# A change to a kernel

A Trainium2 kernel in raw Bass. Each change is traced through the code before it is run; then its result is given, and at the end why.

## The inputs

From the reference program:

~~~python
kernel_name = 'mk_adj_resnorm_d1_adj_r2_7f86a3'
~~~

The reference program's inputs, by name, type and shape:

~~~text
x: float32 [4096, 128]
adj: float32 [4096, 4096]
L0_gnn_gat_W: float32 [3, 128, 128]
L0_gnn_gat_a: float32 [3, 256, 1]
L0_gnn_edge_Wih: float32 [384, 128]
L0_gnn_edge_Whh: float32 [384, 128]
L0_gnn_edge_bih: float32 [384]
L0_gnn_edge_bhh: float32 [384]
L0_gnn_node_Wih: float32 [384, 128]
L0_gnn_node_Whh: float32 [384, 128]
L0_gnn_node_bih: float32 [384]
L0_gnn_node_bhh: float32 [384]
~~~

## The kernel

This version passes the check below. Parts that the changes do not touch are left out, as marked.

~~~python
import itertools
import numpy as np
from contextlib import ExitStack
import concourse.bass as bass
import concourse.mybir as mybir
P = 128
N = 4096
T = N // P
HEADS = 3
G3 = 3 * P
ALPHA = 0.2
NEG_INF = -9.0e15
EPS = 1e-5
KC = 9
SLOTS = 4 * KC
RND = 5
SEG = N // 4
CAND = 32
GT = 4
NG = T // GT
CH = GT * KC
Q = 32
GP = GT * P
ROW = P + 4
# ... lines 25 to 29 left out
ALU = mybir.AluOpType
ACT = mybir.ActivationFunctionType
AX = mybir.AxisListType
def build(nc, d, out):
    ctx = ExitStack()
    with ctx:
        def sb(name, shape, dt=fp32):
            return ctx.enter_context(nc.sbuf_tensor(name, shape, dt))
        def pb(name, shape, dt=fp32):
            return ctx.enter_context(nc.psum_tensor(name, shape, dt))
        def sem(name):
            return ctx.enter_context(nc.semaphore(name))
        e_dram = nc.dram_tensor("e_rows", (2 * HEADS, N), fp32, kind="Internal").ap()
        table = nc.dram_tensor("table", (N + 1, ROW), fp32, kind="Internal").ap()
        TX = sb("TX", [P, T, ROW])
        X = TX[:, :, 0:P]
        ST = sb("ST", [P, N])
        NST = sb("NST", [P, N])
        E6 = sb("E6", [P, T, 2 * HEADS])
        diag = sb("diag", [P, T])
        W = sb("W", [P, HEADS, P])
        WT = sb("WT", [P, HEADS, P])
        a12 = sb("a12", [P, 2 * HEADS])
        U = sb("U", [P, 4 * HEADS])
# ... lines 54 to 66 left out
        AV = sb("AV", [P, NG, SLOTS])
        MB = sb("MB", [P, NG, 4, SLOTS])
        IDX = sb("IDX", [P, NG, CH])
        TG = sb("TG", [P, NG, CH])
# ... lines 71 to 76 left out
        V = sb("V", [P, GT, CAND])
        I = sb("I", [P, GT, CAND], u32)
        K = sb("K", [P, GT * CAND])
        K0 = sb("K0", [P, GT * CAND])
        Ks = sb("Ks", [P, GT * CAND], u32)
        KK = sb("KK", [P, 2, GT * CAND], u32)
        QK = sb("QK", [P, 2, 2, 4, CAND])
        S = sb("S", [P, 2, 8 * RND])
        Ku = sb("Ku", [P, 2, SLOTS], u32)
        F = sb("F", [P, 4, SLOTS])
        MH = sb("MH", [P, 4, SLOTS])
        QF = sb("QF", [P, 3, GT, KC])
        HS = sb("HS", [P, 2, P])
        EQ = sb("EQ", [P, HEADS, SLOTS])
        ER = sb("ER", [P, 4 * HEADS, SLOTS])
        sm = sb("sm", [P, 3, 4 * HEADS])
        MN = sb("MN", [P, 4, SLOTS])
        WH = sb("WH", [P, HEADS, SLOTS])
        WQ = sb("WQ", [P, GT, KC, HEADS])
# ... lines 96 to 99 left out
        def tick_cell():
            n = next(cells)
            return tick[:, n:n + 1]
        arena = sb("arena", [P, 7 * N + 256])
        def at(start, size):
            assert start + size <= 7 * N + 256
            return arena[:, start:start + size]
        A = [at(r * N, N) for r in range(4)]
# ... lines 108 to 117 left out
        NS = at(at4, HEADS * GP).rearrange("p (h i) -> p h i", h=HEADS)
        SN = at(at4 + HEADS * GP, GP)
        SC1 = [NST[:, k * GP:(k + 1) * GP] for k in range(6)]
        SC2 = [at(at4 + (HEADS + 1 + k) * GP, GP) for k in range(6)]
# ... lines 122 to 126 left out
        gH2 = sb("gH2", [P, 2 * HEADS])
        xg = [sb(f"xg{i}", [P, GP]) for i in range(2)]
        at5 = at4 + (HEADS + 7) * GP
        gs = at(at5, GP)
        yc, *yo = (at(at5 + k * GP, GP).rearrange("p (t f) -> p t f", f=P) for k in (1, 2, 3))
        st6 = sb("st6", [P, GT, 6])
        mv = sb("mv", [P, GT, 2])
        rstd = sb("rstd", [P, GT])
        GR = pb("GR", [P, 4, GP])
        B = [pb(f"B{i}", [P, 4 * P]) for i in range(4)] + [GR[:, 0, :]]
        s_load = sem("s_load")
        s_c = sem("s_c")
        s_cb = sem("s_cb")
        s_u = sem("s_u")
        s_ue = sem("s_ue")
        block = ctx.enter_context(nc.Block())
        g = {k: sem("g_" + k) for k in (
            "ld", "at", "off", "off2", "pm", "mm", "ev", "e", "ed", "eg", "a", "aoff", "ep", "att", "mx",
            "ex", "w", "tr", "cp", "num", "nev", "sup", "sev", "chain")}
        fe, fn, gf = ({k: sem(pre + k) for k in ("gates", "tanh", "pre", "n", "new", "chain")} for pre in ("fe_", "fn_", "gf_"))
        y, gy = ({k: sem(pre + k) for k in ("sum", "tr", "y", "sq", "norm", "out", "chain")} for pre in ("y_", "gy_"))
        s_wsum, s_sn, s_oh2, s_d2a = map(sem, ("s_wsum", "s_sn", "s_oh2", "s_d2a"))
        a_in = [sem(f"a_in{r}") for r in range(4)]
        h_in = [sem(f"h_in{r}") for r in range(2)]
        h2_in = [sem(f"h2_in{r}") for r in range(2)]
        s_max, s_scan, s_chk, s_sel, s_idx, s_mm, s_hev, s_e, s_score, s_zero, s_tab, s_ok, s_okm, s_flag = map(sem, (
            "s_max", "s_scan", "s_chk", "s_sel", "s_idx", "s_mm", "s_hev", "s_e", "s_score", "s_zero", "s_tab", "s_ok", "s_okm", "s_flag"))
        s_half = sem("s_half")
        x_in = [sem(f"x_in{i}") for i in range(2)]
        gx_in = sem("gx_in")
        s_oh = sem("s_oh")
        s_d1 = sem("s_d1")
        s_carry = sem("s_carry")
        s_pool = sem("s_pool")
        s_pidx, s_soft, s_ex, s_d2, s_num, s_ns, s_sup = map(sem, (
            "s_pidx", "s_soft", "s_ex", "s_d2", "s_num", "s_ns", "s_sup"))
        LOADS = 16 * 14
        def arrived_x(eng, n, par):
            eng.wait_ge(x_in[par], (n - par) * 8 + 16)
        def arrived(eng, G, par):
            eng.wait_ge(h2_in[par], (G - par) * (8 * CH) + 16 * CH)
        def gates(pe, s, n, k, src, x):
            pe.wait_ge(s["pre"], n + 1)
            for b in range(2):
                nc.tensor.matmul(GR[:, b, :], Wi[:, k, b * P:(b + 1) * P], src, start=True, stop=False)
                nc.tensor.matmul(GR[:, b, :], Wh[:, k, b * P:(b + 1) * P], x, start=False, stop=True)
            nc.tensor.matmul(GR[:, 2, :], Wi[:, k, 2 * P:], src, start=True, stop=True)
            nc.tensor.matmul(GR[:, 3, :], Wh[:, k, 2 * P:], x, start=True, stop=True).then_inc(s["gates"], 1)
        def gates_act(act, s, n, k, sc, for_pool=False):
            act.wait_ge(s["gates"], n + 1)
            act.wait_ge(s["new"], n + 1)
            nc.scalar.activation(sc[0], GR[:, 0, :], ACT.Tanh, scale=0.5, bias=gb[:, k, 0:1])
            last = nc.scalar.activation(sc[1], GR[:, 1, :], ACT.Tanh, scale=0.5, bias=gb[:, k, 1:2])
            if for_pool:
                last.then_inc(s["chain"], 1)
                act.wait_ge(s["chain"], n + 1)
                nc.scalar.activation(sc[1], sc[1], ACT.Identity, scale=0.5, bias=half[:, 0:1])
                nc.scalar.activation(sc[3], GR[:, 2, :], ACT.Identity, bias=gb[:, k, 2:3])
            nc.scalar.activation(sc[2], GR[:, 3, :], ACT.Identity, scale=0.5, bias=gb[:, k, 3:4]).then_inc(s["tanh"], 1)
        def cand_act(act, s, n, k, sc, for_pool=False):
            act.wait_ge(s["pre"], n + 2)
            if for_pool:
                nc.scalar.activation(sc[5], sc[4], ACT.Tanh).then_inc(s["n"], 1)
            else:
                nc.scalar.activation(sc[5], sc[4], ACT.Tanh, bias=gb[:, k, 2:3]).then_inc(s["n"], 1)
        def cand_dve(dve, s, n, sc):
            dve.wait_ge(s["tanh"], n + 1)
            nc.vector.scalar_tensor_tensor(sc[4], sc[0], 1.0, sc[2], ALU.add, ALU.mult).then_inc(s["chain"], 1)
            dve.wait_ge(s["chain"], 3 * n + 1)
            nc.vector.tensor_tensor(sc[4], sc[4], GR[:, 2, :], ALU.add).then_inc(s["pre"], 1)
        def new_dve(dve, s, n, sc, x, dest):
            dve.wait_ge(s["n"], n + 1)
            nc.vector.tensor_tensor(sc[4], x, sc[5], ALU.subtract).then_inc(s["chain"], 1)
            dve.wait_ge(s["chain"], 3 * n + 2)
            nc.vector.scalar_tensor_tensor(sc[4], sc[1], 1.0, sc[4], ALU.add, ALU.mult).then_inc(s["chain"], 1)
            dve.wait_ge(s["chain"], 3 * n + 3)
            nc.vector.scalar_tensor_tensor(dest, sc[4], 0.5, sc[5], ALU.mult, ALU.add).then_inc(s["new"], 1)
        def sum_dve(dve, s, n, G, node, made):
            dve.wait_ge(*made)
            nc.vector.tensor_tensor(gs, node, ST[:, bass.ds(G * GP, GP)], ALU.add).then_inc(s["sum"], 1)
        def back_pe(pe, s, n):
            pe.wait_ge(s["sum"], n + 1)
            pe.wait_ge(s["y"], n + 1)
            for r in range(GT):
                last = nc.tensor.transpose(B[3][:, r * P:(r + 1) * P], gs[:, r * P:(r + 1) * P], ident[:, :])
            last.then_inc(s["tr"], 1)
        def y_dve(dve, s, n, G):
            dve.wait_ge(s["tr"], n + 1)
            dve.wait_ge(s["norm"], n + 1)
            for r in range(GT):
                last = nc.vector.scalar_tensor_tensor(yc[:, r, :], B[3][:, r * P:(r + 1) * P], diag[:, bass.ds(G * GT + r, 1)],
                                                      TX[:, bass.ds(G * GT + r, 1), 0:P].rearrange("p a f -> p (a f)"), ALU.mult, ALU.add)
            last.then_inc(s["chain"], 1)
            dve.wait_ge(s["chain"], 3 * n + 1)
            nc.vector.memset(tick_cell(), 0.0)
            for r in range(GT):
                last = nc.vector.bn_stats(st6[:, r, :], yc[:, r, :])
            last.then_inc(s["chain"], 1)
            dve.wait_ge(s["chain"], 3 * n + 2)
            nc.vector.memset(tick_cell(), 0.0)
            for r in range(GT):
                last = nc.vector.bn_aggr(mv[:, r, :], st6[:, r, :])
            last.then_inc(s["y"], 1)
        def dev_act(act, s, n):
            act.wait_ge(s["y"], n + 2)
            nc.scalar.activation(rstd[:, :], mv[:, :, 1], ACT.Sqrt, bias=eps[:, 0:1]).then_inc(s["sq"], 1)
        def norm_dve(dve, s, n, par):
            dve.wait_ge(s["sq"], n + 1)
            nc.vector.reciprocal(rstd[:, :], rstd[:, :]).then_inc(s["chain"], 1)
            dve.wait_ge(s["chain"], 3 * n + 3)
            dve.wait_ge(s["out"], 16 * n + 16)
            for r in range(GT):
                last = nc.vector.tensor_scalar(yo[par][:, r, :], yc[:, r, :], mv[:, r, 0:1], rstd[:, r:r + 1], ALU.subtract, ALU.mult)
            last.then_inc(s["norm"], 1)
        def store(sp, s, n, par):
            sp.wait_ge(s["norm"], n + 2)
            sp.dma_start(out.rearrange("(t p) f -> p t f", p=P)[:, bass.ds(n * GT, GT), :], yo[par]).then_inc(s["out"], 16)
        def rest(eng, run):
            eng.wait_ge(s_flag, 1)
            with eng.If(eng.value_load(flag[0:1, 0:1], min_val=0, max_val=1) > 0):
                run()
        @block.sync
        def _(sp):
            with nc.allow_non_contiguous_dma(reason="small"):
                sp.dma_start(TX[:, :, 0:P], d["x1"][1:N + 1, :].rearrange("(t p) f -> p t f", p=P)).then_inc(s_load, 16)
                sp.dma_start(iota[:, :], d["iota"]).then_inc(s_load, 16)
# ... lines 253 to 264 left out
            def load_adj(G):
                for r in range(GT):
                    t = G * GT + r
                    sp.wait_ge(s_scan, t + 1)
                    sp.wait_ge(s_chk, t + 1)
                    sp.dma_start(A[r], d["adj"][bass.ds(t * P, P), :]).then_inc(a_in[r], 16)
            def load_x(G, par, done):
                sp.wait_ge(done, G + 1)
                sp.dma_start(xg[par][:, :], d["xT"][:, bass.ds(G * GP, GP)]).then_inc(x_in[par], 16)
            load_adj(0)
            with sp.Fori(0, NG // 2 - 1) as it:
                for u in range(2):
                    load_adj(it * 2 + 1 + u)
                    load_x(it * 2 + u, u, fe["new"])
            load_adj(NG - 1)
            load_x(NG - 2, 0, fe["new"])
            load_x(NG - 1, 1, fe["new"])
            sp.wait_ge(s_zero, 1)
            sp.dma_start(table[0:1, :], zrow[0:1, :]).then_inc(s_tab, 16)
            sp.wait_ge(s_score, 1)
            for k in range(4):
                sp.dma_start(table[1 + k * 8 * P:1 + (k + 1) * 8 * P, :].rearrange("(t p) f -> p t f", p=P), TX[:, k * 8:(k + 1) * 8, :]).then_inc(s_tab, 16)
            sp.wait_ge(fe["new"], NG + 2)
            load_x(0, 0, fn["new"])
            with sp.Fori(0, NG // 2 - 1) as it:
                for u in range(2):
                    load_x(it * 2 + 1 + u, 1 - u, fn["new"])
                    store(sp, y, it * 2 + u, u)
            load_x(NG - 1, 1, fn["new"])
            store(sp, y, NG - 2, 0)
            store(sp, y, NG - 1, 1)
            sp.wait_ge(y["out"], 16 * (NG + 2))
            def general():
                sp.dma_start(off, d["off"]).then_inc(g["ld"], 16)
                adjT = d["adjT"].rearrange("(j p) i -> p j i", p=P)
                with sp.Fori(0, T) as t:
                    sp.wait_ge(g["mm"], t + 1)
                    sp.dma_start(gA[:, :].rearrange("p (j i) -> p j i", i=P), adjT[:, :, bass.ds(t * P, P)]).then_inc(g["at"], 16)
                sp.wait_ge(g["ed"], T + 1)
                with nc.allow_non_contiguous_dma(reason="the scores as rows"):
                    for k in range(2 * HEADS):
                        sp.dma_start(e_dram[k, :].rearrange("(t p) -> p t", p=P), E6[:, :, k]).then_inc(g["eg"], 16)
                sp.wait_ge(g["eg"], 16 * 2 * HEADS)
                with sp.Fori(0, T) as t:
                    sp.wait_ge(g["w"], t * HEADS + 1)
                    sp.dma_start(gA[:, :], d["adj"][bass.ds(t * P, P), :]).then_inc(g["a"], 16)
                    for h in range(HEADS):
                        sp.wait_ge(g["att"], t * HEADS + h + 1)
                        sp.dma_start(gEp[:, :], e_dram[h:h + 1, :].to_broadcast([P, N])).then_inc(g["ep"], 16)
                        sp.dma_start(gEm[:, :], e_dram[HEADS + h:HEADS + h + 1, :].to_broadcast([P, N])).then_inc(g["ep"], 16)
                with sp.Fori(0, NG) as G:
                    sp.wait_ge(gf["new"], G * 2 + 1)
                    sp.dma_start(xg[0][:, :], d["xT"][:, bass.ds(G * GP, GP)]).then_inc(gx_in, 16)
                    store(sp, gy, G, 0)
                sp.wait_ge(gy["out"], 16 * (NG + 1))
            rest(sp, general)
        @block.gpsimd
        def _(pool):
            nc.gpsimd.memset(ones[:, :], 1.0).then_inc(s_c, 1)
            nc.gpsimd.memset(eps[:, :], EPS).then_inc(s_c, 1)
            nc.gpsimd.memset(half[:, :], 0.5).then_inc(s_c, 1)
            pool.sem_inc(fe["pre"], 1)
            pool.sem_inc(fe["new"], 2)
            nc.gpsimd.memset(TX[:, :, P:], 0.0).then_inc(s_c, 1)
            nc.gpsimd.memset(ptick[:, :], 0.0).then_inc(s_carry, 1)
# ... lines 330 to 332 left out
            def carry(n):
                pool.wait_ge(s_carry, n + 1)
                nc.gpsimd.tensor_tensor(ptick[0:1, 1:2], ptick[0:1, 0:1], ptick[0:1, 0:1], ALU.add).then_inc(s_carry, 1)
            def tt(o, a, b, op, s):
                return nc.gpsimd.tensor_tensor(o, a, b, op).then_inc(s, 1)
            def cand_pool(n):
                pool.wait_ge(fe["tanh"], n + 1)
                tt(SC1[4], SC1[0], SC1[2], ALU.mult, s_pool)
                pool.wait_ge(s_pool, n * 4 + 1)
                tt(SC1[4], SC1[4], SC1[2], ALU.add, s_pool)
                pool.wait_ge(s_pool, n * 4 + 2)
                tt(SC1[4], SC1[4], SC1[3], ALU.add, fe["pre"])
            def new_pool(n, par):
                pool.wait_ge(fe["n"], n + 1)
                tt(SC1[4], xg[par][:, :], SC1[5], ALU.subtract, s_pool)
                pool.wait_ge(s_pool, n * 4 + 3)
                tt(SC1[4], SC1[4], SC1[1], ALU.mult, s_pool)
                pool.wait_ge(s_pool, n * 4 + 4)
                tt(ST[:, bass.ds(n * GP, GP)], SC1[4], SC1[5], ALU.add, fe["new"])
# ... lines 352 to 371 left out
            pool.wait_ge(s_mm, T + 8)
            with pool.Fori(0, NG // 2) as it:
                for par in range(2):
                    pool.wait_ge(s_num, it * 2 * GT + par * GT + 4)
# ... lines 376 to 379 left out
                    for n in range(CH):
                        pool.indirect_dma_start(HG2[par][:, n, :], None, table, bass.IndirectOffsetOnAxis(idx[par][:, n:n + 1], axis=0),
                                                bounds_check=last_row, oob_is_err=False).then_inc(h2_in[par], 16)
        @block.vector
        def _(dve):
            dve.sem_inc(g["w"], 1)
            dve.sem_inc(g["att"], 1)
            for s in (y, gy):
                dve.sem_inc(s["y"], 1)
                dve.sem_inc(s["norm"], 1)
            for s in (fn, gf):
                dve.sem_inc(s["pre"], 1)
            dve.sem_inc(fn["new"], 2)
            dve.sem_inc(gf["new"], 1)
            dve.sem_inc(y["out"], 32)
            dve.sem_inc(gy["out"], 16)
            dve.sem_inc(s_scan, 4)
            dve.sem_inc(g["ed"], 1)
            dve.wait_ge(s_load, LOADS)
            for k in range(2):
                nc.vector.tensor_tensor(gb[:, k, 0:2], bT[:, 2 * k, 0:2], bT[:, 2 * k + 1, 0:2], ALU.add).then_inc(s_cb, 1)
                nc.vector.tensor_copy(gb[:, k, 2:3], bT[:, 2 * k, 2:3]).then_inc(s_cb, 1)
                nc.vector.tensor_scalar(gb[:, k, 3:4], bT[:, 2 * k + 1, 2:3], 0.5, None, ALU.mult).then_inc(s_cb, 1)
            dve.wait_ge(s_cb, 6)
            nc.vector.tensor_scalar(gb[:, :, 0:2], gb[:, :, 0:2], 0.5, None, ALU.mult).then_inc(s_cb, 1)
            dve.wait_ge(s_u, 1)
            for k, o in ((0, 0), (3, 3), (6, 3), (9, 0)):
                last = nc.vector.tensor_copy(U[:, k:k + 3], B[2][:, o:o + 3])
            last.then_inc(s_ue, 1)
            def chain(sem, base):
                count = [0]
                def done(ins, wait=True):
                    ins.then_inc(sem, 1)
                    count[0] += 1
                    if wait:
                        dve.wait_ge(sem, base + count[0])
                return done, count
            def carry():
                nc.vector.memset(tick_cell(), 0.0)
            SEL = 65
            def select(it, par):
                G = it * 2 + par
# ... lines 422 to 432 left out
                KF = KK[:, :, :].bitcast(fp32)
# ... lines 434 to 498 left out
            dve.wait_ge(s_chk, T + 4)
            done, count = chain(s_ok, 0)
            done(nc.vector.tensor_reduce(chk[:, 0:1], MB[:, :, :, :].rearrange("p a b s -> p (a b s)"), AX.X, ALU.add), False)
            done(nc.vector.tensor_scalar(E6[:, :, 0], diag[:, :], 0.0, None, ALU.is_gt))
            done(nc.vector.tensor_tensor(E6[:, :, 1], sgn[:, :, 0], E6[:, :, 0], ALU.subtract))
            done(nc.vector.tensor_reduce(chk[:, 1:2], E6[:, :, 1], AX.X, ALU.add), False)
            done(nc.vector.tensor_reduce(chk[:, 3:4], sgn[:, :, 1], AX.X, ALU.add))
            nc.vector.tensor_tensor(chk[:, 2:3], chk[:, 1:2], chk[:, 0:1], ALU.subtract).then_inc(s_okm, 1)
            dve.wait_ge(s_okm, 2)
            done(nc.vector.tensor_scalar(chk[0:1, 4:5], B[3][0:1, 0:1], 0.0, None, ALU.not_equal))
            nc.vector.scalar_tensor_tensor(flag[0:1, 0:1], B[3][0:1, 1:2], 0.0, chk[0:1, 4:5], ALU.not_equal, ALU.max).then_inc(s_flag, 1)
            dve.wait_ge(s_e, T)
            EB = B[2][:, 0:T * HEADS].rearrange("p (t h) -> p t h", h=HEADS)
            done(nc.vector.tensor_scalar(E6[:, :, 0:HEADS], EB, ALPHA, None, ALU.mult))
            nc.vector.tensor_tensor(TX[:, :, P:P + HEADS], E6[:, :, 0:HEADS], EB, ALU.max).then_inc(s_score, 1)
            dve.wait_ge(s_score, 1)
            SOFT = 43
            def softmax(G, par):
                done, count = chain(s_soft, G * SOFT)
                arrived(dve, G, par)
                H = HG2[par].rearrange("p (t k) f -> p t k f", k=KC)
                B4 = lambda x: x[:, :, :].rearrange("p (b h) s -> p b h s", h=HEADS)
                for q in range(4):
                    for t in range(GT):
                        o = EQ[Q * t:Q * (t + 1), :, :].rearrange("p h (k q) -> p k h q", q=4)[:, :, :, q]
                        done(nc.vector.tensor_copy(o, H[Q * q:Q * (q + 1), t, :, P:P + HEADS]), q == 3 and t == GT - 1)
                mb = MB[:, bass.ds(G, 1), :, :].rearrange("p a b s -> p (a b) s")
                each_head = lambda x: x.unsqueeze(2).to_broadcast([P, 4, HEADS, SLOTS])
                each_row = lambda x: x.unsqueeze(1).to_broadcast([P, 4, HEADS, SLOTS])
                done(nc.vector.tensor_scalar(MN[:, :, :], mb, 1.0, -NEG_INF, ALU.subtract, ALU.mult), False)
                done(nc.vector.tensor_tensor(B4(ER), each_row(EQ[:, :, :]), each_head(mb), ALU.mult))
                done(nc.vector.tensor_tensor(B4(ER), B4(ER), each_head(MN[:, :, :]), ALU.add))
                done(nc.vector.tensor_reduce(sm[:, 0, :], ER[:, :, :], AX.X, ALU.max))
                nc.vector.tensor_tensor(ER[:, :, :], ER[:, :, :], sm[:, 0, :].unsqueeze(2).to_broadcast([P, 4 * HEADS, SLOTS]), ALU.subtract).then_inc(s_ex, 1)
                done(nc.vector.tensor_copy(tgt[:, :], TG[:, bass.ds(G, 1), :].rearrange("p a c -> p (a c)")), False)
                dve.wait_ge(s_ex, 2 * G + 2)
                done(nc.vector.tensor_reduce(sm[:, 1, :], ER[:, :, :], AX.X, ALU.add))
                done(nc.vector.tensor_tensor(B4(ER), B4(ER), each_head(mb), ALU.mult), False)
                done(nc.vector.reciprocal(sm[:, 2, :], sm[:, 1, :]))
                done(nc.vector.tensor_tensor(ER[:, :, :], ER[:, :, :], sm[:, 2, :].unsqueeze(2).to_broadcast([P, 4 * HEADS, SLOTS]), ALU.mult))
                done(nc.vector.tensor_reduce(WH[:, :, :], B4(ER).rearrange("p b h s -> p h s b"), AX.X, ALU.add))
                av = AV[:, bass.ds(G, 1), :].to_broadcast([P, HEADS, SLOTS])
                done(nc.vector.tensor_tensor(WH[:, :, :], WH[:, :, :], av, ALU.mult))
                for q in range(4):
                    for t in range(GT):
                        i_ = WH[Q * t:Q * (t + 1), :, :].rearrange("p h (k q) -> p k h q", q=4)[:, :, :, q]
                        done(nc.vector.tensor_copy(WQ[Q * q:Q * (q + 1), t, :, :], i_), q == 3 and t == GT - 1)
                assert count[0] == SOFT, count[0]
            def spread(t, r):
                dve.wait_ge(s_num, t + 7)
                of = tgt[:, r * KC:(r + 1) * KC].unsqueeze(2).to_broadcast([P, KC, P])
                nc.vector.tensor_tensor(OH2[r % 2], iota[:, :].unsqueeze(1).to_broadcast([P, KC, P]), of, ALU.is_equal).then_inc(s_oh2, 1)
                dve.wait_ge(s_oh2, t + 1)
                nc.vector.tensor_tensor(D2[r % 2][:, :, 0, :], OH2[r % 2], WQ[:, r, :, 0:1].to_broadcast([P, KC, P]), ALU.mult).then_inc(s_d2, 1)
            def step(G, par, last):
                m = G - 1
                softmax(G, par)
                if last:
                    cand_dve(dve, fn, m, SC2)
                spread(G * GT, 0)
                if last:
                    new_dve(dve, fn, m, SC2, xg[1 - par][:, :], gs)
                    sum_dve(dve, y, m, m, gs, (fn["new"], m + 3))
                spread(G * GT + 1, 1)
                spread(G * GT + 2, 2)
                if last:
                    y_dve(dve, y, m, m)
                spread(G * GT + 3, 3)
                if last:
                    norm_dve(dve, y, m, 1 - par)
            dve.wait_ge(fe["new"], NG + 2)
            step(0, 0, False)
            with dve.Fori(0, NG // 2 - 1) as it:
                step(it * 2 + 1, 1, True)
                step(it * 2 + 2, 0, True)
            step(NG - 1, 1, True)
            cand_dve(dve, fn, NG - 1, SC2)
            new_dve(dve, fn, NG - 1, SC2, xg[1][:, :], gs)
            sum_dve(dve, y, NG - 1, NG - 1, gs, (fn["new"], NG + 2))
            y_dve(dve, y, NG - 1, NG - 1)
            norm_dve(dve, y, NG - 1, 1)
            def general():
                dve.wait_ge(y["out"], 16 * (NG + 2))
                dve.wait_ge(g["ld"], 16)
                with dve.Fori(0, T) as t:
                    dve.wait_ge(g["at"], 16 * (t + 1))
                    blk = gA[:, bass.ds(t * P, P)]
                    nc.vector.tensor_tensor(blk, blk, off, ALU.mult).then_inc(g["off"], 1)
                    dve.wait_ge(g["off"], t + 1)
                    nc.vector.tensor_scalar(gB[:, :], gA[:, :], 0.0, None, ALU.is_gt)
                    nc.vector.tensor_scalar(gC[:, :], gA[:, :], 0.0, None, ALU.is_lt).then_inc(g["pm"], 1)
                    dve.wait_ge(g["e"], t + 1)
                    nc.vector.tensor_scalar(gH2[:, :], B[4][:, 0:6], ALPHA, None, ALU.mult).then_inc(g["off2"], 1)
                    dve.wait_ge(g["off2"], t + 1)
                    nc.vector.tensor_tensor(E6[:, bass.ds(t, 1), :].rearrange("p a f -> p (a f)"), B[4][:, 0:6], gH2[:, :], ALU.max).then_inc(g["ed"], 1)
                with dve.Fori(0, T) as t:
                    dve.wait_ge(g["a"], 16 * (t + 1))
                    blk = gA[:, bass.ds(t * P, P)]
                    nc.vector.tensor_tensor(blk, blk, off, ALU.mult).then_inc(g["aoff"], 1)
                    dve.wait_ge(g["aoff"], t + 1)
                    for h in range(HEADS):
                        i = t * HEADS + h
                        c = [0]
                        def link(ins):
                            ins.then_inc(g["chain"], 1)
                            c[0] += 1
                            dve.wait_ge(g["chain"], i * 5 + c[0])
                        dve.wait_ge(g["ep"], 32 * (i + 1))
                        dve.wait_ge(g["tr"], 8 * i + 1)
                        link(nc.vector.scalar_tensor_tensor(gB[:, :], gA[:, :], 0.0, gEp[:, :], ALU.is_gt, ALU.mult))
                        link(nc.vector.scalar_tensor_tensor(gC[:, :], gA[:, :], 0.0, gEm[:, :], ALU.is_lt, ALU.mult))
                        nc.vector.tensor_tensor(gB[:, :], gB[:, :], gC[:, :], ALU.add).then_inc(g["att"], 1)
                        dve.wait_ge(g["att"], i + 2)
                        link(nc.vector.tensor_scalar(gC[:, :], gA[:, :], 0.0, NEG_INF, ALU.is_equal, ALU.mult))
                        link(nc.vector.tensor_tensor(gB[:, :], gB[:, :], gC[:, :], ALU.add))
                        nc.vector.tensor_reduce(gmx[:, 1:2], gB[:, :], AX.X, ALU.max, negate=True).then_inc(g["mx"], 1)
                        dve.wait_ge(g["ex"], i + 1)
                        link(nc.vector.reciprocal(gmx[:, 3:4], gmx[:, 2:3]))
                        nc.vector.scalar_tensor_tensor(gB[:, :], gB[:, :], gmx[:, 3:4], gA[:, :], ALU.mult, ALU.mult).then_inc(g["w"], 1)
                with dve.Fori(0, NG) as G:
                    cand_dve(dve, gf, G * 2, SC2)
                    dve.wait_ge(gx_in, 16 * (G + 1))
                    new_dve(dve, gf, G * 2, SC2, xg[0][:, :], ST[:, bass.ds(G * GP, GP)])
                    cand_dve(dve, gf, G * 2 + 1, SC2)
                    new_dve(dve, gf, G * 2 + 1, SC2, xg[0][:, :], gs)
                    sum_dve(dve, gy, G, G, gs, (gf["new"], G * 2 + 3))
                    y_dve(dve, gy, G, G)
                    norm_dve(dve, gy, G, 0)
            rest(dve, general)
        @block.scalar
        def _(act):
            act.sem_inc(g["ev"], 1)
            act.sem_inc(g["cp"], 1)
            act.sem_inc(g["nev"], 1)
            act.sem_inc(g["sev"], 1)
            act.sem_inc(s_chk, 4)
            act.sem_inc(s_hev, 2)
            act.sem_inc(s_ns, 2)
            def count_signs(t, r):
                act.wait_ge(s_chk, t + 4)
                nc.scalar.activation(junk, A[r], ACT.Sign, accum_out=sgn[:, bass.ds(t, 1), 0:1].rearrange("p a b -> p (a b)")).then_inc(s_half, 1)
                act.wait_ge(s_half, t + 1)
                nc.scalar.activation(junk, A[r], ACT.Relu, scale=-1.0, accum_out=sgn[:, bass.ds(t, 1), 1:2].rearrange("p a b -> p (a b)")).then_inc(s_chk, 1)
            def weigh(G, par):
                for r in range(GT):
                    act.wait_ge(s_oh, G * GT + r + 1)
                    for c in range(KC):
                        last = nc.scalar.activation(D1[r][:, c, 0, :], D1[r][:, c, 1, :], ACT.Copy, scale=vQ[par][:, r * KC + c:r * KC + c + 1])
                    last.then_inc(s_d1, 1)
            def evict(t, r):
                act.wait_ge(s_mm, t + 9)
                nc.scalar.activation(ST[:, bass.ds(t * P, P)], B[r % 2][:, 0:P], ACT.Copy)
                nc.scalar.activation(HS[:, r % 2, :], B[r % 2][:, P:2 * P], ACT.Copy).then_inc(s_hev, 1)
            def step1(G, par, edge, ahead):
                weigh(G, par)
                if edge:
                    gates_act(act, fe, G - 1, 0, SC1, True)
                for r in range(GT):
                    t = G * GT + r
                    if ahead:
                        act.wait_ge(a_in[r], 16 * (G + 2))
                        count_signs(t + GT, r)
                    evict(t, r)
                    if edge and r == 0:
                        cand_act(act, fe, G - 1, 0, SC1, True)
            for r in range(GT):
                act.wait_ge(a_in[r], 16)
# ... lines 666 to 668 left out
            step1(0, 0, False, True)
            with act.Fori(0, NG // 2 - 1) as it:
                step1(it * 2 + 1, 1, True, True)
                step1(it * 2 + 2, 0, True, True)
            step1(NG - 1, 1, True, False)
            gates_act(act, fe, NG - 1, 0, SC1, True)
            cand_act(act, fe, NG - 1, 0, SC1, True)
            def spread(t, r):
                act.wait_ge(s_oh2, t + 1)
                for c in range(KC):
                    for h in range(1, HEADS):
                        last = nc.scalar.activation(D2[r % 2][:, c, h, :], OH2[r % 2][:, c, :], ACT.Copy, scale=WQ[:, r, c, h:h + 1])
                last.then_inc(s_d2a, 1)
            def evict2(t, r):
                act.wait_ge(s_num, t + 9)
                nc.scalar.activation(NS[:, :, r * P:(r + 1) * P], B[r % 2][:, 0:G3].rearrange("p (h i) -> p h i", h=HEADS), ACT.Copy).then_inc(s_ns, 1)
            def mean_heads(G):
                act.wait_ge(s_wsum, G + 1)
                nc.scalar.activation(SN, B[2][:, :], ACT.Copy, scale=1.0 / HEADS).then_inc(s_sn, 1)
            def step2(G, last):
                m = G - 1
                if last:
                    mean_heads(m)
                act.wait_ge(s_ex, 2 * G + 1)
                nc.scalar.activation(ER[:, :, :], ER[:, :, :], ACT.Exp).then_inc(s_ex, 1)
                if last:
                    gates_act(act, fn, m, 1, SC2)
                t = G * GT
                spread(t, 0)
                if last:
                    cand_act(act, fn, m, 1, SC2)
                spread(t + 1, 1)
                evict2(t, 0)
                spread(t + 2, 2)
                evict2(t + 1, 1)
                if last:
                    dev_act(act, y, m)
                spread(t + 3, 3)
                evict2(t + 2, 2)
                evict2(t + 3, 3)
            step2(0, False)
            with act.Fori(0, NG // 2 - 1) as it:
                step2(it * 2 + 1, True)
                step2(it * 2 + 2, True)
            step2(NG - 1, True)
            mean_heads(NG - 1)
            gates_act(act, fn, NG - 1, 1, SC2)
            cand_act(act, fn, NG - 1, 1, SC2)
            dev_act(act, y, NG - 1)
            def general():
                with act.Fori(0, T) as t:
                    act.wait_ge(g["mm"], t + 2)
                    nc.scalar.activation(ST[:, bass.ds(t * P, P)], B[0][:, 0:P], ACT.Copy)
                    nc.scalar.activation(gH[:, :], B[0][:, P:G3], ACT.Copy).then_inc(g["ev"], 1)
                with act.Fori(0, T) as t:
                    for h in range(HEADS):
                        i = t * HEADS + h
                        act.wait_ge(g["mx"], i + 1)
                        nc.scalar.activation(gB[:, :], gB[:, :], ACT.Exp, bias=gmx[:, 1:2], accum_out=gmx[:, 2:3]).then_inc(g["ex"], 1)
                        for q in range(8):
                            act.wait_ge(g["tr"], 8 * i + q + 2)
                            nc.scalar.activation(gW[:, q * 512:(q + 1) * 512], B[q % 2][:, :], ACT.Copy).then_inc(g["cp"], 1)
                        act.wait_ge(g["num"], i + 1)
                        nc.scalar.activation(gN[:, h, :], B[2][:, 0:P], ACT.Copy).then_inc(g["nev"], 1)
                    act.wait_ge(g["sup"], t + 1)
                    nc.scalar.activation(NST[:, bass.ds(t * P, P)], B[3][:, 0:P], ACT.Copy, scale=1.0 / HEADS).then_inc(g["sev"], 1)
                with act.Fori(0, NG) as G:
                    for k in range(2):
                        gates_act(act, gf, G * 2 + k, k, SC2)
                        cand_act(act, gf, G * 2 + k, k, SC2)
                    dev_act(act, gy, G)
            rest(act, general)
        @block.tensor
        def _(pe):
# ... lines 743 to 745 left out
            pe.sem_inc(g["tr"], 1)
# ... lines 747 to 753 left out
            def edge_gates(G, par):
                pe.wait_ge(s_hev, G * GT + GT + 2)
                arrived_x(pe, G, par)
                gates(pe, fe, G, 0, ST[:, bass.ds(G * GP, GP)], xg[par][:, :])
# ... lines 758 to 770 left out
            sums(0, 0, False)
            with pe.Fori(0, NG // 2 - 1) as it:
                sums(it * 2 + 1, 1, True)
                sums(it * 2 + 2, 0, True)
# ... lines 775 to 778 left out
            def heads(t, r, rows):
                pe.wait_ge(s_d2, t + 1)
                pe.wait_ge(s_d2a, t + 1)
                pe.wait_ge(s_ns, t + 1)
                for c in range(KC):
                    last = nc.tensor.matmul(B[r % 2][:, 0:G3], rows(r, c), D2[r % 2][:, c, :, :].rearrange("p h i -> p (h i)"), start=(c == 0), stop=(c == KC - 1))
                last.then_inc(s_num, 1)
            def node(G, par):
                pe.wait_ge(s_ns, G * GT + GT + 2)
                for h in range(HEADS):
                    last = nc.tensor.matmul(B[2][:, :], W[:, h, :], NS[:, h, :], start=(h == 0), stop=(h == HEADS - 1))
                last.then_inc(s_wsum, 1)
                pe.wait_ge(s_sn, G + 1)
                arrived_x(pe, G + NG, par)
                gates(pe, fn, G, 1, SN, xg[par][:, :])
            def step(G, par, last):
                if last:
                    node(G - 1, 1 - par)
                rows = lambda r, c: HG2[par][:, r * KC + c, 0:P]
                t = G * GT
                heads(t, 0, rows)
                heads(t + 1, 1, rows)
                if last:
                    back_pe(pe, y, G - 1)
                heads(t + 2, 2, rows)
                heads(t + 3, 3, rows)
            pe.wait_ge(s_score, 1)
            pe.wait_ge(fe["pre"], NG + 1)
            step(0, 0, False)
            with pe.Fori(0, NG // 2 - 1) as it:
                step(it * 2 + 1, 1, True)
                step(it * 2 + 2, 0, True)
            step(NG - 1, 1, True)
            node(NG - 1, 1)
            back_pe(pe, y, NG - 1)
            def general():
                pe.wait_ge(g["ld"], 16)
                with pe.Fori(0, T) as t:
                    pe.wait_ge(g["pm"], t + 1)
                    pe.wait_ge(g["ev"], t + 1)
                    for k, src in enumerate((gA, gB, gC)):
                        for j in range(T):
                            last = nc.tensor.matmul(B[0][:, k * P:(k + 1) * P], X[:, j, :], src[:, j * P:(j + 1) * P], start=(j == 0), stop=(j == T - 1))
                    last.then_inc(g["mm"], 1)
                    pe.wait_ge(g["ev"], t + 2)
                    pe.wait_ge(g["ed"], t + 1)
                    nc.tensor.matmul(B[4][:, 0:6], gH[:, 0:P], U[:, 0:6], start=True, stop=False)
                    nc.tensor.matmul(B[4][:, 0:6], gH[:, P:], U[:, 6:12], start=False, stop=True).then_inc(g["e"], 1)
                with pe.Fori(0, T) as t:
                    for h in range(HEADS):
                        i = t * HEADS + h
                        pe.wait_ge(g["w"], i + 2)
                        for q in range(8):
                            if q < 2:
                                pe.wait_ge(g["cp"], 8 * i + 1)
                            else:
                                pe.wait_ge(g["cp"], 8 * i + q)
                            for j in range(4):
                                last = nc.tensor.transpose(B[q % 2][:, j * P:(j + 1) * P], gB[:, (4 * q + j) * P:(4 * q + j + 1) * P], ident[:, :])
                            last.then_inc(g["tr"], 1)
                        pe.wait_ge(g["cp"], 8 * i + 8 + 1)
                        pe.wait_ge(g["nev"], i + 1)
                        for j in range(T):
                            last = nc.tensor.matmul(B[2][:, 0:P], X[:, j, :], gW[:, j * P:(j + 1) * P], start=(j == 0), stop=(j == T - 1))
                        last.then_inc(g["num"], 1)
                    pe.wait_ge(g["nev"], (t + 1) * HEADS + 1)
                    pe.wait_ge(g["sev"], t + 1)
                    for h in range(HEADS):
                        last = nc.tensor.matmul(B[3][:, 0:P], W[:, h, :], gN[:, h, :], start=(h == 0), stop=(h == HEADS - 1))
                    last.then_inc(g["sup"], 1)
                with pe.Fori(0, NG) as G:
                    pe.wait_ge(g["sev"], T + 1)
                    pe.wait_ge(gx_in, 16 * (G + 1))
                    for k, src in enumerate((ST, NST)):
                        gates(pe, gf, G * 2 + k, k, src[:, bass.ds(G * GP, GP)], xg[0][:, :])
                    back_pe(pe, gy, G)
            rest(pe, general)
def kernel(x, adj, L0_gnn_gat_W, L0_gnn_gat_a, L0_gnn_edge_Wih, L0_gnn_edge_Whh, L0_gnn_edge_bih, L0_gnn_edge_bhh,
# ... lines 857 to 864 left out
    arrays = {
# ... lines 866 to 872 left out
        "iota": np.tile(np.arange(P, dtype=np.float32), (P, 1)),
        "rq": quad % Q,
        "bounds": np.tile(np.stack([np.arange(4), np.arange(1, 5)]).astype(np.float32) * N, (P, 1, 1)),
        "seg1": np.tile(np.repeat(np.arange(4, dtype=np.float32) * SEG + 1, 8), (P, GT)) + quad // Q * N,
# ... lines 877 to 879 left out
    d = {k: nc.dram_tensor("in_" + k, v.shape, mybir.dt.from_np(v.dtype), kind="ExternalInput").ap() for k, v in arrays.items()}
    out = nc.dram_tensor("out", (N, P), fp32, kind="ExternalOutput").ap()
# ... lines 882 to 885 left out
~~~

## The check

Each version is built for the chip and then run in the instruction-level simulator with its race detector on. The run must end, and the outputs must be finite and agree with the reference within bounds. A version can fail by a data race, a semaphore race, a deadlock, NaN or inf, wrong values, a read of memory that it has not written, or a refusal by the build. The simulator fills memory that was never written with NaN and refuses most reads of bytes that still belong to an earlier tile.

## Change 1, to the kernel above

~~~diff
--- before.py
+++ after.py
@@ -144,7 +144,7 @@
             "ld", "at", "off", "off2", "pm", "mm", "ev", "e", "ed", "eg", "a", "aoff", "ep", "att", "mx",
             "ex", "w", "tr", "cp", "num", "nev", "sup", "sev", "chain")}
         fe, fn, gf = ({k: sem(pre + k) for k in ("gates", "tanh", "pre", "n", "new", "chain")} for pre in ("fe_", "fn_", "gf_"))
-        y, gy = ({k: sem(pre + k) for k in ("sum", "tr", "y", "sq", "norm", "out", "chain")} for pre in ("y_", "gy_"))
+        y, gy = ({k: sem(pre + k) for k in ("sum", "tr", "y", "sq", "norm", "out0", "out1", "chain")} for pre in ("y_", "gy_"))
         s_wsum, s_sn, s_oh2, s_d2a = map(sem, ("s_wsum", "s_sn", "s_oh2", "s_d2a"))
         a_in = [sem(f"a_in{r}") for r in range(4)]
         h_in = [sem(f"h_in{r}") for r in range(2)]
@@ -230,17 +230,17 @@
         def dev_act(act, s, n):
             act.wait_ge(s["y"], n + 2)
             nc.scalar.activation(rstd[:, :], mv[:, :, 1], ACT.Sqrt, bias=eps[:, 0:1]).then_inc(s["sq"], 1)
-        def norm_dve(dve, s, n, par):
+        def norm_dve(dve, s, n, par, stored):
             dve.wait_ge(s["sq"], n + 1)
             nc.vector.reciprocal(rstd[:, :], rstd[:, :]).then_inc(s["chain"], 1)
             dve.wait_ge(s["chain"], 3 * n + 3)
-            dve.wait_ge(s["out"], 16 * n + 16)
+            dve.wait_ge(s[f"out{par}"], 16 * (stored + 1))
             for r in range(GT):
                 last = nc.vector.tensor_scalar(yo[par][:, r, :], yc[:, r, :], mv[:, r, 0:1], rstd[:, r:r + 1], ALU.subtract, ALU.mult)
             last.then_inc(s["norm"], 1)
         def store(sp, s, n, par):
             sp.wait_ge(s["norm"], n + 2)
-            sp.dma_start(out.rearrange("(t p) f -> p t f", p=P)[:, bass.ds(n * GT, GT), :], yo[par]).then_inc(s["out"], 16)
+            sp.dma_start(out.rearrange("(t p) f -> p t f", p=P)[:, bass.ds(n * GT, GT), :], yo[par]).then_inc(s[f"out{par}"], 16)
         def rest(eng, run):
             eng.wait_ge(s_flag, 1)
             with eng.If(eng.value_load(flag[0:1, 0:1], min_val=0, max_val=1) > 0):
@@ -286,14 +286,15 @@
                 sp.dma_start(table[1 + k * 8 * P:1 + (k + 1) * 8 * P, :].rearrange("(t p) f -> p t f", p=P), TX[:, k * 8:(k + 1) * 8, :]).then_inc(s_tab, 16)
             sp.wait_ge(fe["new"], NG + 2)
             load_x(0, 0, fn["new"])
-            with sp.Fori(0, NG // 2 - 1) as it:
+            load_x(1, 1, fn["new"])
+            with sp.Fori(1, NG // 2) as it:
                 for u in range(2):
-                    load_x(it * 2 + 1 + u, 1 - u, fn["new"])
-                    store(sp, y, it * 2 + u, u)
-            load_x(NG - 1, 1, fn["new"])
+                    load_x(it * 2 + u, u, fn["new"])
+                    store(sp, y, it * 2 + u - 2, u)
             store(sp, y, NG - 2, 0)
             store(sp, y, NG - 1, 1)
-            sp.wait_ge(y["out"], 16 * (NG + 2))
+            for k in range(2):
+                sp.wait_ge(y[f"out{k}"], 16 * (NG // 2 + 1))
             def general():
                 sp.dma_start(off, d["off"]).then_inc(g["ld"], 16)
                 adjT = d["adjT"].rearrange("(j p) i -> p j i", p=P)
@@ -316,7 +317,7 @@
                     sp.wait_ge(gf["new"], G * 2 + 1)
                     sp.dma_start(xg[0][:, :], d["xT"][:, bass.ds(G * GP, GP)]).then_inc(gx_in, 16)
                     store(sp, gy, G, 0)
-                sp.wait_ge(gy["out"], 16 * (NG + 1))
+                sp.wait_ge(gy["out0"], 16 * (NG + 1))
             rest(sp, general)
         @block.gpsimd
         def _(pool):
@@ -391,8 +392,9 @@
                 dve.sem_inc(s["pre"], 1)
             dve.sem_inc(fn["new"], 2)
             dve.sem_inc(gf["new"], 1)
-            dve.sem_inc(y["out"], 32)
-            dve.sem_inc(gy["out"], 16)
+            dve.sem_inc(y["out0"], 16)
+            dve.sem_inc(y["out1"], 16)
+            dve.sem_inc(gy["out0"], 16)
             dve.sem_inc(s_scan, 4)
             dve.sem_inc(g["ed"], 1)
             dve.wait_ge(s_load, LOADS)
@@ -513,7 +515,7 @@
             nc.vector.tensor_tensor(TX[:, :, P:P + HEADS], E6[:, :, 0:HEADS], EB, ALU.max).then_inc(s_score, 1)
             dve.wait_ge(s_score, 1)
             SOFT = 43
-            def softmax(G, par):
+            def softmax(G, par, between):
                 done, count = chain(s_soft, G * SOFT)
                 arrived(dve, G, par)
                 H = HG2[par].rearrange("p (t k) f -> p t k f", k=KC)
@@ -531,6 +533,7 @@
                 done(nc.vector.tensor_reduce(sm[:, 0, :], ER[:, :, :], AX.X, ALU.max))
                 nc.vector.tensor_tensor(ER[:, :, :], ER[:, :, :], sm[:, 0, :].unsqueeze(2).to_broadcast([P, 4 * HEADS, SLOTS]), ALU.subtract).then_inc(s_ex, 1)
                 done(nc.vector.tensor_copy(tgt[:, :], TG[:, bass.ds(G, 1), :].rearrange("p a c -> p (a c)")), False)
+                between()
                 dve.wait_ge(s_ex, 2 * G + 2)
                 done(nc.vector.tensor_reduce(sm[:, 1, :], ER[:, :, :], AX.X, ALU.add))
                 done(nc.vector.tensor_tensor(B4(ER), B4(ER), each_head(mb), ALU.mult), False)
@@ -550,35 +553,35 @@
                 nc.vector.tensor_tensor(OH2[r % 2], iota[:, :].unsqueeze(1).to_broadcast([P, KC, P]), of, ALU.is_equal).then_inc(s_oh2, 1)
                 dve.wait_ge(s_oh2, t + 1)
                 nc.vector.tensor_tensor(D2[r % 2][:, :, 0, :], OH2[r % 2], WQ[:, r, :, 0:1].to_broadcast([P, KC, P]), ALU.mult).then_inc(s_d2, 1)
-            def step(G, par, last):
-                m = G - 1
-                softmax(G, par)
-                if last:
-                    cand_dve(dve, fn, m, SC2)
+            def finish(m, par, before):
+                y_dve(dve, y, m, m)
+                norm_dve(dve, y, m, par, before)
+            def new_and_sum(m, par):
+                new_dve(dve, fn, m, SC2, xg[par][:, :], gs)
+                sum_dve(dve, y, m, m, gs, (fn["new"], m + 3))
+            def step(G, par, node, done, before=0):
+                softmax(G, par, lambda: finish(G - 2, par, before) if done else None)
                 spread(G * GT, 0)
-                if last:
-                    new_dve(dve, fn, m, SC2, xg[1 - par][:, :], gs)
-                    sum_dve(dve, y, m, m, gs, (fn["new"], m + 3))
                 spread(G * GT + 1, 1)
                 spread(G * GT + 2, 2)
-                if last:
-                    y_dve(dve, y, m, m)
+                if node:
+                    cand_dve(dve, fn, G - 1, SC2)
                 spread(G * GT + 3, 3)
-                if last:
-                    norm_dve(dve, y, m, 1 - par)
+                if node:
+                    new_and_sum(G - 1, 1 - par)
             dve.wait_ge(fe["new"], NG + 2)
-            step(0, 0, False)
-            with dve.Fori(0, NG // 2 - 1) as it:
-                step(it * 2 + 1, 1, True)
-                step(it * 2 + 2, 0, True)
-            step(NG - 1, 1, True)
+            step(0, 0, False, False)
+            step(1, 1, True, False)
+            with dve.Fori(1, NG // 2) as it:
+                step(it * 2, 0, True, True, it - 1)
+                step(it * 2 + 1, 1, True, True, it - 1)
+            finish(NG - 2, 0, NG // 2 - 1)
             cand_dve(dve, fn, NG - 1, SC2)
-            new_dve(dve, fn, NG - 1, SC2, xg[1][:, :], gs)
-            sum_dve(dve, y, NG - 1, NG - 1, gs, (fn["new"], NG + 2))
-            y_dve(dve, y, NG - 1, NG - 1)
-            norm_dve(dve, y, NG - 1, 1)
+            new_and_sum(NG - 1, 1)
+            finish(NG - 1, 1, NG // 2 - 1)
             def general():
-                dve.wait_ge(y["out"], 16 * (NG + 2))
+                for k in range(2):
+                    dve.wait_ge(y[f"out{k}"], 16 * (NG // 2 + 1))
                 dve.wait_ge(g["ld"], 16)
                 with dve.Fori(0, T) as t:
                     dve.wait_ge(g["at"], 16 * (t + 1))
@@ -623,7 +626,7 @@
                     new_dve(dve, gf, G * 2 + 1, SC2, xg[0][:, :], gs)
                     sum_dve(dve, gy, G, G, gs, (gf["new"], G * 2 + 3))
                     y_dve(dve, gy, G, G)
-                    norm_dve(dve, gy, G, 0)
+                    norm_dve(dve, gy, G, 0, G)
             rest(dve, general)
         @block.scalar
         def _(act):
@@ -685,33 +688,36 @@
             def mean_heads(G):
                 act.wait_ge(s_wsum, G + 1)
                 nc.scalar.activation(SN, B[2][:, :], ACT.Copy, scale=1.0 / HEADS).then_inc(s_sn, 1)
-            def step2(G, last):
+            def step2(G, node, done):
                 m = G - 1
-                if last:
-                    mean_heads(m)
+                t = G * GT
                 act.wait_ge(s_ex, 2 * G + 1)
                 nc.scalar.activation(ER[:, :, :], ER[:, :, :], ACT.Exp).then_inc(s_ex, 1)
-                if last:
-                    gates_act(act, fn, m, 1, SC2)
-                t = G * GT
+                if node:
+                    evict2(t - 1, 3)
+                if done:
+                    dev_act(act, y, G - 2)
                 spread(t, 0)
-                if last:
-                    cand_act(act, fn, m, 1, SC2)
+                if node:
+                    mean_heads(m)
                 spread(t + 1, 1)
                 evict2(t, 0)
                 spread(t + 2, 2)
+                if node:
+                    gates_act(act, fn, m, 1, SC2)
                 evict2(t + 1, 1)
-                if last:
-                    dev_act(act, y, m)
                 spread(t + 3, 3)
+                if node:
+                    cand_act(act, fn, m, 1, SC2)
                 evict2(t + 2, 2)
-                evict2(t + 3, 3)
-            step2(0, False)
-            with act.Fori(0, NG // 2 - 1) as it:
-                step2(it * 2 + 1, True)
-                step2(it * 2 + 2, True)
-            step2(NG - 1, True)
+            step2(0, False, False)
+            step2(1, True, False)
+            with act.Fori(1, NG // 2) as it:
+                step2(it * 2, True, True)
+                step2(it * 2 + 1, True, True)
+            evict2(T - 1, 3)
             mean_heads(NG - 1)
+            dev_act(act, y, NG - 2)
             gates_act(act, fn, NG - 1, 1, SC2)
             cand_act(act, fn, NG - 1, 1, SC2)
             dev_act(act, y, NG - 1)
@@ -783,25 +789,28 @@
                 for c in range(KC):
                     last = nc.tensor.matmul(B[r % 2][:, 0:G3], rows(r, c), D2[r % 2][:, c, :, :].rearrange("p h i -> p (h i)"), start=(c == 0), stop=(c == KC - 1))
                 last.then_inc(s_num, 1)
-            def node(G, par):
+            def times_w(G):
                 pe.wait_ge(s_ns, G * GT + GT + 2)
                 for h in range(HEADS):
                     last = nc.tensor.matmul(B[2][:, :], W[:, h, :], NS[:, h, :], start=(h == 0), stop=(h == HEADS - 1))
                 last.then_inc(s_wsum, 1)
+            def node_gates(G, par):
                 pe.wait_ge(s_sn, G + 1)
                 arrived_x(pe, G + NG, par)
                 gates(pe, fn, G, 1, SN, xg[par][:, :])
-            def step(G, par, last):
-                if last:
-                    node(G - 1, 1 - par)
+            def step(G, par, node):
                 rows = lambda r, c: HG2[par][:, r * KC + c, 0:P]
                 t = G * GT
                 heads(t, 0, rows)
+                if node:
+                    times_w(G - 1)
                 heads(t + 1, 1, rows)
-                if last:
-                    back_pe(pe, y, G - 1)
+                if node:
+                    node_gates(G - 1, 1 - par)
                 heads(t + 2, 2, rows)
                 heads(t + 3, 3, rows)
+                if node:
+                    back_pe(pe, y, G - 1)
             pe.wait_ge(s_score, 1)
             pe.wait_ge(fe["pre"], NG + 1)
             step(0, 0, False)
@@ -809,7 +818,8 @@
                 step(it * 2 + 1, 1, True)
                 step(it * 2 + 2, 0, True)
             step(NG - 1, 1, True)
-            node(NG - 1, 1)
+            times_w(NG - 1)
+            node_gates(NG - 1, 1)
             back_pe(pe, y, NG - 1)
             def general():
                 pe.wait_ge(g["ld"], 16)
~~~

### Trace

1. The diff, in order.
- `y`/`gy`: semaphore `out` becomes `out0`, `out1`.
- `norm_dve` waits `out{par}` at `16 * (stored + 1)`; `store` increments `out{par}`.
- Sync queue: `load_x(1, 1)` is hoisted, the loop runs `it` = 1..3, and stores trail by two groups; the final waits are split.
- Vector: start credits are split. `softmax` gets `between()` after the `tgt` copy, running `finish(G - 2)`. `cand_dve` moves after `spread` 2, and `new_and_sum` to the end of the step.
- Scalar: `evict2(t - 1, 3)` moves into the next step; `mean_heads`, `gates_act`, `cand_act` and `dev_act` move.
- Tensor: `node` splits into `times_w` (B[2]) after `heads` 0 and `node_gates` (GR) after `heads` 1; `back_pe` (B[3]) moves to the step's end.

2. Store credits, with NG = 8. `out0` starts at 16. `finish(0, 0, 0)` waits 16. In the trip `it` = 2, `finish(2, 0, 1)` waits 32, which needs store 0. `finish(6, 0, 3)` waits 64, which is stores 0, 2 and 4. Parity 1 is alike. The closing wait is 16*5 = 80 = 16 + 4*16. The buffer `yo[par]` therefore has its preceding store complete before rewriting. Each semaphore has at most one store in flight, so its 16 parts cannot mix with another store's. For `gy`, `stored` = G and only `out0` is used; its end, 16*9, agrees.

3. Does the Sync order block anyone? `fn["new"]` starts at 2 and new(m) brings it to m+3. `load_x(2)` waits 3, so new(0) has finished with `xg[0]`; the gates that read it came earlier in that chain. The order is load 2, store 0, load 3, store 1, and so on to load 7, store 5, store 6, store 7. Load m stands behind store m-3, whose norm runs in Vector step m-1; its x is first needed by `node_gates(m)` in step m+1. No cycle arises. `arrived_x` for n = 8 waits 80: four earlier loads, 64, plus one.

4. NS is the first serious suspicion. `heads(4G)` now precedes `times_w(G-1)`, so `s_num` alone no longer keeps `evict2(4G, 0)` from overwriting NS while it is being read. On Scalar, however, `mean_heads(m)` stands between `spread(t, 0)` and `evict2(t, 0)`, with `act.wait_ge(s_wsum, G + 1)`. That increment rides on the last `times_w` matmul, and the Trainium skill's TensorE page says matmuls complete in program order. NS is free. Slot 3 is filled by `evict2(t - 1, 3)` before `times_w(G-1)`, which waits `s_ns` at 4G+2; with 2 starting credits that is evictions through tile 4G-1.

5. B[0]/B[1]: `heads(t)` waits `s_ns >= t + 1`, that is `evict2(t-2)`. For t = 4G+1 this is tile 4G-1, evicted near the beginning of Scalar's step G. B[2]: `times_w(G)` follows `node_gates(G-1)`, which waited `s_sn >= G`, so `mean_heads(G-1)` had read the bank. SN is rewritten only after `times_w(G)`, which Tensor runs after the gates that read SN. These close. The starting value of `s_num` is in an omitted line; `spread`'s `t + 7`, `evict2`'s `t + 9` and the unchanged gather wait all fit 8.

6. Does the new interleaving deadlock? Middle trip G = 4, t = 16:
- Vector issues the subtraction raising `s_ex` to 9, then enters `finish(2)`.
- Scalar does Exp, then `evict2(15, 3)` for heads 15, which were fed in step 3; then `dev_act(2)`.
- `finish(2)` needs `back_pe(2)`, last in Tensor step 3, fed by `new_and_sum(2)` at the end of Vector step 3. Its aggregate brings `y` to 4, as `dev_act(2)` waits; `sq` then releases norm 2.
- Scalar `spread(16)` feeds heads 16; `times_w(3)` feeds `mean_heads(3)`; then `spread(17)` and `evict2(16)`.
- Tensor runs heads 17 and `node_gates(3)`, with `pre >= 4` from cand 2. Scalar `spread(18)` needs Vector's spread 18, which waits only for heads 16. `gates_act(3)` then feeds `cand_dve(3)`.
- Vector `spread(19)` lets Scalar reach `cand_act(3)`, which feeds `new_and_sum(3)`, and that feeds `back_pe(3)`.
Every wait points backwards in this list.

7. First trips: step 0 has neither `node` nor `done`. Step 1 has `node` only; Scalar's `evict2(3, 3)` precedes `mean_heads(0)`. Tensor's own loop still covers 1..6 and then 7, with the same group numbers. The loop trip `it` = 1 runs `finish(0)` and `finish(1)`; `it` = 3 runs `finish(4)` and `finish(5)`. The epilogue has 6 and 7, so each group is finished once.

8. SC2 is another suspicion. `gates_act` waits `new >= n + 1`, but with two credits that proves only new(n-2), while new(n-1) still reads `sc[1]`. In the loop, new(n-1) ends Vector step n; Scalar's `act.wait_ge(s_ex, 2 * G + 1)` in step n+1 follows that step. In the epilogue no Exp comes between, but `dev_act(act, y, NG - 2)` precedes `gates_act(7)`. It waits `y >= 8`, raised by `finish(6)` after new(6). Both ends close. `sc[5]` is serialised by `cand_dve(n)` following new(n-1) on Vector and by `pre`; for `sc[4]`, `sum_dve`'s wait on `fn["new"]` at m+3 stands between new(n-1) and `cand_dve(n)`.

9. gs: new(G-1) overwrites it at the end of step G; `finish(G-2)` in that step waited `s["tr"]` for the transposes that read it. At the tail, `finish(6)` precedes new(7). `sum_dve` waits m+3, and for m = 7 that equals the old NG+2. B[3]: `back_pe(n)` waits `y >= n + 1`, so `y_dve(n-1)` has finished reading. The buffers `yc`, `mv` and `rstd` pass through `norm >= n + 1`, `y` and `sq`.

10. `between()` inside the softmax: ER belongs to Scalar's Exp at that time, and `finish` touches none of ER, `sm` or `tgt`. The count on `s_soft` stays 43, since `finish` uses `y["chain"]` (3n+1, 3n+2, 3n+3). The unwaited `tgt` copy is covered by the next waited `done`. WQ is rewritten only after `s_ex` reaches 2G+2, and Exp follows the previous step's spreads on the Scalar queue, which the Trainium skill's PSUM page calls strict FIFO.

11. Build: `tick_cell` is called two times per traced `y_dve`. Formerly `y_dve` was traced in two loop steps, the last step, the tail and `general`, five times; now it is two in the loop, two tail finishes and `general`, five again. Two added semaphores stay below the 256 on the core, of which some are reserved, by the printed names. No new operand kind or memory appears; `it * 2 - 2` starts at 0 with `it` = 1.

12. Tail: `times_w(7)` needs `evict2(31, 3)`, issued just before `mean_heads(7)`. `dev_act(6)` needs `back_pe(6)`, which precedes `times_w(7)` on Tensor. `gates_act(7)`, `cand_dve(7)`, new(7), `back_pe(7)` and `finish(7, 1, 3)` follow in order. `general` keeps both store waits.

13. No fault survives. The riskiest new access is `evict2(4G, 0)` writing NS beside `times_w(G-1)`; `act.wait_ge(s_wsum, G + 1)` in `mean_heads` closes it. The tail reuse of SC2 comes next and is closed by `dev_act(act, y, NG - 2)`. The forecast is a pass, with the omitted `sums` and start credits as the remaining uncertainty.

Verdict before the run: it passes the check (chance of passing: 90 in 100).

### Result

The version passed the check.

## Why change 1 passed

A near version failed with a semaphore race:

~~~text
SemaphoreRace: DVE (I-1691) waits for semaphore $152 y_out >= 48, which can be met by SP (I-247) (incremented it to 48) and also by SP (I-265) (incremented it to 64): on hardware the wait may pass after either.
~~~

From that version to this one (the hunks that bear on the fault; 3 others are left out):

~~~diff
--- before.py
+++ after.py
@@ -145,5 +145,5 @@
             "ex", "w", "tr", "cp", "num", "nev", "sup", "sev", "chain")}
         fe, fn, gf = ({k: sem(pre + k) for k in ("gates", "tanh", "pre", "n", "new", "chain")} for pre in ("fe_", "fn_", "gf_"))
-        y, gy = ({k: sem(pre + k) for k in ("sum", "tr", "y", "sq", "norm", "out", "chain")} for pre in ("y_", "gy_"))
+        y, gy = ({k: sem(pre + k) for k in ("sum", "tr", "y", "sq", "norm", "out0", "out1", "chain")} for pre in ("y_", "gy_"))
         s_wsum, s_sn, s_oh2, s_d2a = map(sem, ("s_wsum", "s_sn", "s_oh2", "s_d2a"))
         a_in = [sem(f"a_in{r}") for r in range(4)]
@@ -231,9 +231,9 @@
             act.wait_ge(s["y"], n + 2)
             nc.scalar.activation(rstd[:, :], mv[:, :, 1], ACT.Sqrt, bias=eps[:, 0:1]).then_inc(s["sq"], 1)
-        def norm_dve(dve, s, n, par):
+        def norm_dve(dve, s, n, par, stored):
             dve.wait_ge(s["sq"], n + 1)
             nc.vector.reciprocal(rstd[:, :], rstd[:, :]).then_inc(s["chain"], 1)
             dve.wait_ge(s["chain"], 3 * n + 3)
-            dve.wait_ge(s["out"], 16 * n + 16)
+            dve.wait_ge(s[f"out{par}"], 16 * (stored + 1))
             for r in range(GT):
                 last = nc.vector.tensor_scalar(yo[par][:, r, :], yc[:, r, :], mv[:, r, 0:1], rstd[:, r:r + 1], ALU.subtract, ALU.mult)
@@ -241,5 +241,5 @@
         def store(sp, s, n, par):
             sp.wait_ge(s["norm"], n + 2)
-            sp.dma_start(out.rearrange("(t p) f -> p t f", p=P)[:, bass.ds(n * GT, GT), :], yo[par]).then_inc(s["out"], 16)
+            sp.dma_start(out.rearrange("(t p) f -> p t f", p=P)[:, bass.ds(n * GT, GT), :], yo[par]).then_inc(s[f"out{par}"], 16)
         def rest(eng, run):
             eng.wait_ge(s_flag, 1)
@@ -392,6 +393,7 @@
             dve.sem_inc(fn["new"], 2)
             dve.sem_inc(gf["new"], 1)
-            dve.sem_inc(y["out"], 32)
-            dve.sem_inc(gy["out"], 16)
+            dve.sem_inc(y["out0"], 16)
+            dve.sem_inc(y["out1"], 16)
+            dve.sem_inc(gy["out0"], 16)
             dve.sem_inc(s_scan, 4)
             dve.sem_inc(g["ed"], 1)
@@ -552,12 +554,12 @@
                 dve.wait_ge(s_oh2, t + 1)
                 nc.vector.tensor_tensor(D2[r % 2][:, :, 0, :], OH2[r % 2], WQ[:, r, :, 0:1].to_broadcast([P, KC, P]), ALU.mult).then_inc(s_d2, 1)
-            def finish(m, par):
+            def finish(m, par, before):
                 y_dve(dve, y, m, m)
-                norm_dve(dve, y, m, par)
+                norm_dve(dve, y, m, par, before)
             def new_and_sum(m, par):
                 new_dve(dve, fn, m, SC2, xg[par][:, :], gs)
                 sum_dve(dve, y, m, m, gs, (fn["new"], m + 3))
-            def step(G, par, node, done):
-                softmax(G, par, lambda: finish(G - 2, par) if done else None)
+            def step(G, par, node, done, before=0):
+                softmax(G, par, lambda: finish(G - 2, par, before) if done else None)
                 spread(G * GT, 0)
                 spread(G * GT + 1, 1)
@@ -572,12 +574,13 @@
             step(1, 1, True, False)
             with dve.Fori(1, NG // 2) as it:
-                step(it * 2, 0, True, True)
-                step(it * 2 + 1, 1, True, True)
-            finish(NG - 2, 0)
+                step(it * 2, 0, True, True, it - 1)
+                step(it * 2 + 1, 1, True, True, it - 1)
+            finish(NG - 2, 0, NG // 2 - 1)
             cand_dve(dve, fn, NG - 1, SC2)
             new_and_sum(NG - 1, 1)
-            finish(NG - 1, 1)
+            finish(NG - 1, 1, NG // 2 - 1)
             def general():
-                dve.wait_ge(y["out"], 16 * (NG + 2))
+                for k in range(2):
+                    dve.wait_ge(y[f"out{k}"], 16 * (NG // 2 + 1))
                 dve.wait_ge(g["ld"], 16)
                 with dve.Fori(0, T) as t:
~~~

The change could most easily have broken at reuse of the two output buffers. `finish(2)` now runs in Vector step 4, when stores 0 and 1 may both be in flight.

The near version waits `16 * n + 16` on one semaphore starting at 32. For n = 2 that is 48. Store 0 raises it to 48 and store 1 to 64, and store 1 needs only norm 1. The message names exactly these values, so the wait may pass without store 0 being complete while `yo[0]` is rewritten.

Here `dve.wait_ge(s[f"out{par}"], 16 * (stored + 1))` asks 32 of `out0`, which starts at 16. Only store 0 can supply it: store 2 waits for norm 2, which stands behind this wait. The message faults a wait that an unordered increment can meet, and the Trainium skill's DMA page advises a form that avoids this: one semaphore per in-flight slot.

The starting kernel has the shared count too. Likely protection: load 2 is queued after store 0, and `cand_dve` for node 2 depends on that load's arrival before norm 2. The change queues load 2 before store 0; load 3 follows store 0, but its gates come after `finish(2)`. That explanation was not run separately.

On a chip. No chip run of this version is shown, and a pass in the simulator leaves that open.

The trace in hindsight. The forecast was right. Step 2 decided it: "Each semaphore has at most one store in flight". Recounted, `out0` goes 16, 32, 48, 64, 80 over stores 0, 2, 4 and 6, and each store of a parity waits for a norm that waited for the store before it.

Step 13 named NS as the riskiest access, which is closed as stated; the near run shows that the store count was a live danger too. The pass settles, for the simulator, the doubt about the left-out `sums` and the `s_num` starting credit, on which step 5 rested by fitting 8.

To carry over. When a change delays a double-buffer's reuse and reorders the loads and stores on its queue, check whether two stores in flight share a counted semaphore. A wait for the older store is safe when the newer store's increment is ordered after that wait or after the older store's increment.
